# A change to a kernel

A Trainium2 kernel in raw Bass. Each change is traced through the code before it is run; then its result is given, and at the end why.

## The inputs

From the reference program:

~~~python
kernel_name = 'mk_vit_tower_cls_d2_tok_img768_r4_f3ec01'
~~~

The reference program's inputs, by name, type and shape:

~~~text
x: float32 [16, 3, 96, 96]
cls_tok: float32 [1, 1, 192]
L0_tok_W_proj: float32 [192, 768]
L0_tok_b_proj: float32 [192]
L0_attn_w_qkv: float32 [576, 192]
L0_attn_b_qkv: float32 [576]
L0_attn_w_proj: float32 [192, 192]
L0_attn_b_proj: float32 [192]
L0_ffn_gate_w: float32 [192, 4]
L0_ffn_gate_b: float32 [4]
L0_ffn_gate_center: float32 [4]
L0_ffn_w1: float32 [4, 192, 768]
L0_ffn_b1: float32 [4, 768]
L0_ffn_w2: float32 [4, 768, 192]
L0_ffn_b2: float32 [4, 192]
L1_attn_w_qkv: float32 [192, 576]
L1_attn_w_proj: float32 [192, 192]
L1_attn_b_proj: float32 [192]
L1_ffn_scale: float32 [192]
L1_ffn_gate_w: float32 [16, 192]
L1_ffn_gate_b: float32 [16]
L1_ffn_w1: float32 [16, 192, 384]
L1_ffn_b1: float32 [16, 384]
L1_ffn_w2: float32 [16, 192, 192]
L1_ffn_b2: float32 [16, 192]
~~~

## The kernel

This version passes the check below. Parts that the changes do not touch are left out, as marked.

~~~python
from contextlib import ExitStack
import concourse.bass as bass
from concourse import mybir
F32 = mybir.dt.float32
F32R = mybir.dt.float32r
ALU = mybir.AluOpType
ACT = mybir.ActivationFunctionType
AX_X = mybir.AxisListType.X
P = 128
IMAGES = 16
PATCH = 16
SIDE = 6
CHANNELS = 3
EMBED = 192
REST = EMBED - P
SEQ = SIDE * SIDE + 1
TOKENS = IMAGES * SEQ
HALF = TOKENS // 2
HALF_IMAGES = IMAGES // 2
TILES = (TOKENS + P - 1) // P
LAST = TOKENS - (TILES - 1) * P
PATCH_CHUNKS = CHANNELS * PATCH * PATCH // P
HEADS = 12
HEAD = EMBED // HEADS
HEADS_A = P // HEAD
HEADS_B = HEADS - HEADS_A
TRIO = 3
TRIOS = HEADS // TRIO
VCOLS = TRIO * HEAD + TRIO
STACK = TRIO * SEQ
# ... lines 31 to 37 left out
UNITS = 3
# ... lines 39 to 44 left out
GROUPS = [[0, 1, 2], [3, 4, 5], [6, 7], [8, 9, 10], [11, 12, 13], [14, 15]]
EARLY = dict(ident=P, cos=HALF, sin=HALF, head=HEADS_A, trio=TRIO * HEAD, bqk=6, bv=2, bproj=EMBED)
# ... lines 47 to 51 left out
    at, out = 0, {}
# ... lines 53 to 56 left out
EARLY_AT, EARLY_N = places(EARLY)
# ... lines 58 to 66 left out
FFN0_N = 2 * HIDDEN0 + CHUNKS0 * EMBED
# ... lines 68 to 70 left out
def vit_tower(nc, x, w_embed, start, early, late, mult, att0, att1, ffn0, ffn1, v_dram, out):
    ctx = ExitStack()
    with ctx:
# ... lines 74 to 82 left out
        def keep(name, shape, dtype=F32):
# ... lines 84 to 89 left out
        def placed(at, *tensors):
            out_ = []
            for name, shape, dtype in tensors:
                t, at = here(name, shape, dtype, at)
                out_.append(t)
            return out_
# ... lines 96 to 99 left out
        x_hi = keep("x_hi", [P, TOKENS], F32R)
        x_lo = keep("x_lo", [P, TOKENS], F32R)
        x_rest = keep("x_rest", [P, TOKENS], F32R)
        ce = keep("ce", [P, EARLY_N])
# ... lines 104 to 131 left out
        r_split = region(2 * 2 * FFN0_N * 4)
        r_att_w = region(2 * ATT0_N * 4)
        r_att_raw = region(ATT0_N * 4)
# ... lines 135 to 137 left out
        vb = keep("vb", [STACK, IMAGES, TRIOS, VCOLS])
# ... lines 139 to 148 left out
        (a0,) = placed(r_att_w, ("a0", [P, 2, ATT0_N], F32R))
        (a1,) = placed(r_att_w, ("a1", [P, 2, ATT1_N], F32R))
        (f0_raw,) = placed(r_raw, ("f0_raw", [P, 2, FFN0_N], F32))
        (f1_raw,) = placed(r_raw, ("f1_raw", [P, 2, FFN1_N], F32))
        (f0,) = placed(r_split, ("f0", [P, 2, 2, FFN0_N], F32R))
        (f1,) = placed(r_split, ("f1", [P, 2, 2, FFN1_N], F32R))
        up1, down1 = f1[:, :, :, 0:UP1_N], f1[:, :, :, UP1_N:]
        turn1, turn2 = placed(r_work, ("turn1", [P, TOKENS], F32), ("turn2", [P, TOKENS], F32))
        o_sb, k_a, k_b, kb_a, kb_b, probs, probs_t, o_div, o_max = placed(
            r_work, ("o_sb", [SEQ, IMAGES, EMBED], F32), ("k_a", [P, TOKENS], F32), ("k_b", [REST, TOKENS], F32),
            ("kb_a", [P, IMAGES, HEADS_A, SEQ], F32), ("kb_b", [REST, IMAGES, HEADS_B, SEQ], F32),
# ... lines 160 to 172 stand in the diff
        def cut(tensor, at, name):
            return tensor[:, at[name][0]:at[name][1]]
        ident = cut(ce, EARLY_AT, "ident")
        def rows_of(t):
            return P if t < TILES - 1 else LAST
        def halves(ap):
            return ap.rearrange("p (a c) -> p a c", a=2)
        def token_out(t):
            return ps[0:rows_of(t), t // 2, (t % 2) * EMBED:(t % 2 + 1) * EMBED]
        last_out = ps[0:LAST, 2, 0:EMBED]
        def bank_of(tensor, k):
            if k == 2:
                return tensor[0:LAST, TILES - 1, :]
# ... lines 186 to 191 stand in the diff
                    (x_rest[:, s], 1, 0), (x_rest[:, s], 1, 1)]
        wraw_in = [sem(f"wraw_in{c}") for c in range(2)]
        early_in, late_in, mult_in, att0_in, att1_in = (
            sem(s) for s in ("early_in", "late_in", "mult_in", "att0_in", "att1_in"))
        px_in = [sem(f"px_in{c}") for c in range(PATCH_CHUNKS)]
# ... lines 197 to 202 left out
        att_hi_ready, att_lo_ready, att1_hi_ready = sem("att_hi_ready"), sem("att_lo_ready"), sem("att1_hi_ready")
# ... lines 204 to 207 left out
        n_scaled = sem("n_scaled")
        y_ready, z_ready, shift_ready = sem("y_ready"), sem("z_ready"), sem("shift_ready")
        spread2_ready, factor_ready, sums_done = sem("spread2_ready"), sem("factor_ready"), sem("sums_done")
        turned, x_hi_ready, x_lo_ready = sem("turned"), sem("x_hi_ready"), sem("x_lo_ready")
        A = []
# ... lines 213 to 219 stand in the diff
        gate0_done, s0_raw, s0_ready, top0_ready, pick0_ready, left0_ready, chosen_ready = (
            sem(s) for s in ("gate0_done", "s0_raw", "s0_ready", "top0_ready", "pick0_ready", "left0_ready", "chosen_ready"))
        f0_hi_ready, f0_lo_ready, up0_done, hid0_ready, hid0_hi_ready, hid0_lo_ready, down0_done, y0_added, b2_added = (
            sem(s) for s in ("f0_hi_ready", "f0_lo_ready", "up0_done", "hid0_ready", "hid0_hi_ready",
                             "hid0_lo_ready", "down0_done", "y0_added", "b2_added"))
# ... lines 225 to 236 left out
        def _(sp):
            for c in range(PATCH_CHUNKS):
                if c < 2:
                    cols = W_PARTS[c]
                    sp.dma_start(w_raw[:, cols, :], w_embed[:, cols, :]).then_inc(wraw_in[c], 16)
                sp.dma_start(px_raw[:, c, :], x[c]).then_inc(px_in[c], 16)
            sp.dma_start(a0_raw[:], att0).then_inc(att0_in, 16)
            sp.dma_start(start_rows[:], start).then_inc(start_in, 16)
# ... lines 245 to 277 stand in the diff
                    sp.dma_start(f1_raw[:, q, :], ffn1[bass.ds(i * 2 + q, 1)].rearrange("a p c -> (a p) c")
                                 ).then_inc(f1_in[q], 16)
            for k in range(2):
                sp.wait_ge(result_ready, k + 1)
                sp.dma_start(out[k * 2 * P:(k + 1) * 2 * P, :].rearrange("(t p) c -> p t c", p=P), n[:, 2 * k:2 * k + 2, :]
                             ).then_inc(out_done, 16)
            sp.wait_ge(result_ready, 3)
            sp.dma_start(out[4 * P:TOKENS, :], n[0:LAST, 4, :]).then_inc(out_done, 16)
            sp.wait_ge(out_done, 48)
        @block.gpsimd
        def _(pool):
            def power(stage):
                for k, (lo, hi) in enumerate(PARTS):
                    if stage == 3:
                        pool.wait_ge(spread2_ready, k + 1)
                        pool.tensor_tensor(factor[:, lo:hi], spread2[:, lo:hi], minus_half[:, lo:hi], ALU.pow).then_inc(factor_ready, 1)
                    pool.wait_ge(spread_ready, len(PARTS) * stage + k + 1)
                    pool.tensor_tensor(rstd[:, lo:hi], spread[:, lo:hi], minus_half[:, lo:hi], ALU.pow).then_inc(rstd_ready, 1)
# ... lines 296 to 299 left out
            def keys_rest(layer):
                s = A[layer]
                pool.wait_ge(s["k_ready"], 2)
                for b in range(0, IMAGES, HALF_IMAGES):
                    kk = k_b[:, b * SEQ:(b + HALF_IMAGES) * SEQ].rearrange("p (b k) -> p b k", k=SEQ)
                    pool.tensor_tensor(
# ... lines 306 to 309 left out
                        ALU.mult).then_inc(s["keys_pool"], 1)
            def split(raw, hi, lo, hi_sem, hi_count, lo_sem):
                pool.tensor_tensor(hi, raw, one[:, 0:1].broadcast_to(list(raw.shape)), ALU.mult).then_inc(hi_sem, 1)
                pool.wait_ge(hi_sem, hi_count)
                pool.tensor_tensor(lo, raw, hi.bitcast(F32), ALU.subtract).then_inc(lo_sem, 1)
# ... lines 315 to 322 left out
            trio = cut(ce, EARLY_AT, "trio")[0:STACK].rearrange("p (j d) -> p j d", d=HEAD)[:, :, 0:1]
            pool.tensor_copy(vb[:, :, :, TRIO * HEAD:].rearrange("p b g j -> p (b g) j"),
                             trio.rearrange("p j d -> p d j").broadcast_to([STACK, IMAGES * TRIOS, TRIO])
# ... lines 326 to 328 left out
            bias_rows(0, cut(ce, EARLY_AT, "bproj"))
            keys_rest(0)
            pool.wait_ge(mult_hi_ready, 1)
            pool.tensor_tensor(cm_lo[:], cm_raw[:, 0:MULT_SPLIT], cm_hi[:, 0:MULT_SPLIT].bitcast(F32),
                               ALU.subtract).then_inc(mult_lo_ready, 1)
            for e in range(EXPERTS0):
# ... lines 335 to 340 stand in the diff
                if e == 1:
                    power(1)
            pool.wait_ge(att1_in, 16)
            pool.wait_ge(A[0]["proj_done"], 3)
            split(a1_raw[:], a1[:, 0, :], a1[:, 1, :], att1_hi_ready, 1, att_lo_ready)
            power(2)
            bias_rows(2, cut(cl, LATE_AT, "bproj1"))
            keys_rest(1)
            pool.wait_ge(down0_done, EXPERTS0 * CHUNKS0)
            def split_pair(q, i):
# ... lines 351 to 353 left out
                    pool.wait_ge(lin_done, i * (2 * UNITS) + UNITS * (q - 1))
                split(f1_raw[:, q, 0:UP1_N], up1[:, q, 0, :], up1[:, q, 1, :], up1_hi,
                      q + 1 if first else i * 2 + (q + 1), up1_lo)
                if not first:
                    pool.wait_ge(down1_done, i * (2 * UNITS) + UNITS * (q - 1))
# ... lines 359 to 364 stand in the diff
            pool.tensor_tensor(h[:], h[:], y[:], ALU.add).then_inc(h_biased, 1)
            with pool.Fori(1, PAIRS // 2) as i:
                split_pair(0, i)
                split_pair(1, i)
        @block.tensor
        def _(pe):
            def mm(o, lhs, rhs, start, stop):
                return pe.matmul(o, lhs, rhs, start=start, stop=stop, skip_group_check=True)
            def stay_busy(products, bank=7):
                for _ in range(products):
                    mm(ps[:, bank, 0:EMBED], one[:, 0:1].broadcast_to([P, P]), one[:, 0:1].broadcast_to([P, EMBED]), True, True)
            def turn_rows(stage):
# ... lines 377 to 379 left out
                for lo, hi, bank in ((0, 3, 3), (3, TILES, 4)):
                    for t in range(lo, hi):
# ... lines 382 to 391 left out
                        rest = pe.transpose(ps[0:REST, bank + 2, at:at + m], n[0:m, t, P:EMBED], ident[0:m, 0:m])
                    rest.then_inc(turned, 1)
            def features_ready(stage, hf, k):
                if k == 0:
                    pe.wait_ge(x_hi_ready, 4 * stage + 1 + 2 * hf)
                if k == 2:
                    pe.wait_ge(x_lo_ready, 4 * stage + 1 + 2 * hf)
                if k == 3:
                    pe.wait_ge(x_lo_ready, 4 * stage + 2 + 2 * hf)
            def rows_product(w, chunk_at, ready, signal):
                for t in range(TILES):
# ... lines 403 to 405 left out
                    for k, (stat, c, part) in enumerate(passes):
                        at = chunk_at[c]
                        last = mm(token_out(t), stat, w[:, part, at:at + EMBED], k == 0, k == len(passes) - 1)
                    if t % 2 or t == TILES - 1:
                        last.then_inc(signal, 1)
            def attention(layer, w, chunk, units):
                s = A[layer]
                stage = 2 * layer
                pe.wait_ge(att_lo_ready, layer + 1)
                def queries_keys(u, hf):
                    if u >= 2 and hf == 0:
                        pe.wait_ge(s["k_ready"] if layer else s["qk_read"], u - 1)
                    for k, (mov, c, part) in enumerate(features(hf * HALF, HALF)):
                        if u == 0:
                            if k == 0:
                                pe.wait_ge(x_lo_ready, 4 * stage + 1 + 2 * hf)
                            features_ready(stage, hf, k)
# ... lines 423 to 443 stand in the diff
                    bank = 3 + g % 2
                    if g in (0, len(GROUPS) // 2):
                        hf = int(g > 0)
                        pe.wait_ge(s["q_ready"], 6 + 2 * hf)
                        pe.wait_ge(s["keys_act"], HEADS_A * (1 + hf))
                        pe.wait_ge(s["keys_pool"], 1 + hf)
                    if g == 1:
                        pe.wait_ge(s["q_ready"], 8)
                    if g >= 2:
                        pe.wait_ge(s["s_read"], g - 1)
# ... lines 454 to 456 left out
                    for j, b in enumerate(group):
                        last = j == len(group) - 1
                        mm(ps[0:m, bank, 0:HEADS_A * SEQ], qz_a[:, b, 0:m],
                           kb_a[:, b, :, :].rearrange("p h k -> p (h k)"), not layer and j == 0, last)
                        done = mm(ps[0:m, bank, HEADS_A * SEQ:HEADS * SEQ], qz_b[:, b, 0:m],
                                  kb_b[:, b, :, :].rearrange("p h k -> p (h k)"), False, last)
                    done.then_inc(s["s_done"], 1)
                def turn_probs(g):
                    m = SEQ * len(GROUPS[g])
                    pe.wait_ge(s["p_ready"], g + 1)
                    if g >= 2:
                        pe.wait_ge(s["pt_ready"], g - 1)
                    for r in range(TRIOS):
                        last = pe.transpose(ps[0:STACK, 5 + g % 2, r * STACK:r * STACK + m],
                                            probs[0:m, g % 2, r * TRIO:(r + 1) * TRIO, :].rearrange("p h k -> p (h k)"),
# ... lines 472 to 478 stand in the diff
                    if g >= 2:
                        pe.wait_ge(s["o_ready"], g - 1)
                    for j, b in enumerate(GROUPS[g]):
                        bank, at = OUT_BANKS[g % 2][j // 2], (j % 2) * TRIOS * VCOLS
                        for r in range(TRIOS):
                            last = mm(ps[0:SEQ, bank, at + r * VCOLS:at + (r + 1) * VCOLS],
                                      probs_t[:, g % 2, r, j * SEQ:(j + 1) * SEQ], vb[:, b, r, :], True, True)
                    last.then_inc(s["o_done"], 1)
                def turn_outputs(k):
                    hf, rest = divmod(k, 2)
                    m, cols = (REST, slice(P, EMBED)) if rest else (P, slice(0, P))
                    if k == 0:
                        pe.wait_ge(s["o_ready"], len(GROUPS) // 2)
                    if k == 2:
                        pe.wait_ge(s["o_ready"], len(GROUPS))
                    pe.wait_ge(s["pt_ready"] if rest else s["s_read"], len(GROUPS) - 1 + hf)
                    for i in range(HALF_IMAGES):
                        last = pe.transpose(ps[0:m, 3 + 2 * rest + hf, i * SEQ:(i + 1) * SEQ],
                                            o_sb[:, hf * HALF_IMAGES + i, cols], ident[0:SEQ, 0:SEQ])
                    last.then_inc(s["ot_done"], 1)
                groups = len(GROUPS)
# ... lines 500 to 505 stand in the diff
                        turn_probs(g - 1)
                    if g == groups + 1:
                        turn_outputs(1)
                    if g >= 2:
# ... lines 510 to 514 left out
            def gates(stage, name, experts):
                pe.wait_ge(mult_lo_ready, 1)
                for hf in range(2):
                    for k, (mov, c, part) in enumerate(features(hf * HALF, HALF)):
                        features_ready(stage, hf, k)
                        at = MULT_AT[name][0] + c * experts
                        last = mm(ps[0:experts, hf, 0:HALF], (cm_hi, cm_lo)[part][:, at:at + experts], mov, k == 0, k == 4)
                    last.then_inc(rows_done, 1)
            def turn_scores(layer, experts, signal):
                pe.wait_ge(rows_ready, 2 * (layer + 1))
                for t in range(TILES):
                    m = rows_of(t)
                    last = pe.transpose(ps[0:m, 7, t * experts:(t + 1) * experts], score_rows[0:experts, t * P:t * P + m],
                                        ident[0:experts, 0:experts])
                last.then_inc(signal, 1)
# ... lines 530 to 534 left out
            def down(hi, lo, w_hi, w_lo, first, stop, before=None, signal=None, tile_by_tile=False):
                passes = list(enumerate(((hi, w_hi), (hi, w_lo), (lo, w_hi))))
                order = [(t, p) for t in range(TILES) for p in passes] if signal or tile_by_tile else [(t, p) for p in passes for t in range(TILES)]
                for t, (k, (stat, w)) in order:
                    if before:
                        before(t, k)
                    last = mm(token_out(t), stat[:, t * P:t * P + rows_of(t)], w,
                              first and k == 0 and t % 2 == 0, stop and k == 2)
                    if signal and k == 2 and t % 2:
                        last.then_inc(signal, 1)
# ... lines 545 to 547 left out
            for c in range(PATCH_CHUNKS):
# ... lines 549 to 556 left out
                last = down(px_hi[:, c, :], px_lo[:, c, :], w_split[:, 0, c, :], w_split[:, 1, c, :], c == 0, c == PATCH_CHUNKS - 1,
                            before=chunk_ready, signal=embed_done if c == PATCH_CHUNKS - 1 else None)
            last.then_inc(embed_done, 1)
# ... lines 560 to 563 left out
            def up0(u):
# ... lines 565 to 569 left out
                for hf in range(2):
                    for k, (mov, ch, part) in enumerate(features(hf * HALF, HALF)):
                        at = ch * HIDDEN0 + c * P
                        last = mm(ps[:, 3 + 2 * (u % 2) + hf, 0:HALF], f0[:, e % 2, part, at:at + P], mov, k == 0, k == 4)
                last.then_inc(up0_done, 1)
# ... lines 575 to 593 left out
            def turn_gates():
                pe.wait_ge(gate_ready, 1)
                for t in range(TILES):
                    m = rows_of(t)
                    last = pe.transpose(ps[0:EXPERTS1, t // 4, (t % 4) * P:(t % 4) * P + m], gate[0:m, t, :], ident[0:m, 0:m])
# ... lines 599 to 610 left out
            def up1_unit(q, col, bank, signal, between=None):
                for hf in range(2):
                    if hf and between:
                        between()
                    for k, (mov, ch, part) in enumerate(features(hf * HALF, HALF)):
                        at = ch * 2 * UNITS * P + col * P
                        last = mm(ps[:, bank + hf, 0:HALF], up1[:, q, part, at:at + P], mov, k == 0, k == 4)
                last.then_inc(signal, 1)
# ... lines 619 to 624 left out
            def two_pairs(i):
                first = isinstance(i, int)
                for slot in range(2 * UNITS):
                    q, u = divmod(slot, UNITS)
                    unit = i * (2 * UNITS) + slot
                    pair = i * 2 + q
                    if u == 0:
                        pe.wait_ge(up1_lo, pair + 1)
# ... lines 633 to 655 left out
                    if not (first and slot < UNITS):
                        if u == 0:
                            pe.wait_ge(down1_lo, pair)
# ... lines 659 to 664 left out
            for u in range(1, UNITS):
                hi, at = hid1_hi[:, UNITS + u, :], u * EMBED
# ... lines 667 to 673 left out
            for u in range(1, UNITS):
                lo, at, stop = hid1_lo[:, UNITS + u, :], u * EMBED, u == UNITS - 1
                if u == 1:
                    pe.wait_ge(hid1_lo_ready, UNITS * PAIRS - 1)
                for t in range(TILES):
                    if stop and t in (0, 2):
                        pe.wait_ge(last_lo, t // 2 + 1)
                    last = mm(token_out(t), lo[:, t * P:t * P + rows_of(t)], down1[:, 1, 0, at:at + EMBED], False, stop)
                    if stop and t % 2:
                        last.then_inc(sums_done, 1)
                last.then_inc(down1_done, 1)
        @block.scalar
        def _(act):
            def copy(o, i):
                return act.activation(o, i, ACT.Copy)
            def load_table(function):
                act.activation(table_sink[:], one[:], function)
            def feature_hi(stage):
                for k, (bank, lo, hi) in enumerate(TURNED):
                    act.wait_ge(turned, 4 * stage + k + 1)
                    m, dst = (REST, x_rest) if k % 2 else (P, x_hi)
                    copy(dst[0:m, lo:hi], ps[0:m, bank, 0:hi - lo]).then_inc(x_hi_ready, 1)
            def attention(layer):
                s = A[layer]
# ... lines 698 to 709 stand in the diff
                                   ACT.Copy, scale=ce[:, EARLY_AT["head"][0] + hd:EARLY_AT["head"][0] + hd + 1]).then_inc(s["keys_act"], 1)
                def soften(g):
                    m = SEQ * len(GROUPS[g])
                    act.wait_ge(s["s_read"], g + 1)
                    act.activation(probs[0:m, g % 2], probs[0:m, g % 2], ACT.Exp, scale=SCALE).then_inc(s["p_ready"], 1)
                def keep_turned(g):
                    m = SEQ * len(GROUPS[g])
                    act.wait_ge(s["pt_done"], g + 1)
                    if g >= 2:
                        act.wait_ge(s["o_done"], g - 1)
                    copy(probs_t[:, g % 2, :, 0:m],
                         ps[0:STACK, 5 + g % 2, 0:TRIOS * STACK].rearrange("p (r c) -> p r c", c=STACK)[:, :, 0:m]
                         ).then_inc(s["pt_ready"], 1)
# ... lines 723 to 727 left out
                for k in range(4):
                    hf, rest = divmod(k, 2)
# ... lines 730 to 733 left out
                    if layer:
                        copy(dst, src).then_inc(s["ot_hi"], 1)
                    else:
                        at = EARLY_AT["bv"][0] + rest
                        act.activation(dst, src, ACT.Identity, bias=ce[0:m, at:at + 1]).then_inc(s["ot_hi"], 1)
            def keep_rows(layer, experts):
                for hf in range(2):
                    act.wait_ge(rows_done, 2 * layer + hf + 1)
                    copy(score_rows[0:experts, hf * HALF:(hf + 1) * HALF], ps[0:experts, hf, 0:HALF]).then_inc(rows_ready, 1)
            for c in range(PATCH_CHUNKS):
                if c < 2:
                    act.wait_ge(wraw_in[c], 16)
                    copy(w_split[:, 0, W_PARTS[c]], w_raw[:, W_PARTS[c]]).then_inc(px_hi_ready, 1)
                act.wait_ge(px_in[c], 16)
                copy(px_hi[:, c, :], px_raw[:, c, :]).then_inc(px_hi_ready, 1)
            act.wait_ge(att0_in, 16)
            copy(a0[:, 0, :], a0_raw[:]).then_inc(att_hi_ready, 1)
            act.wait_ge(mult_in, 16)
            copy(cm_hi[:], cm_raw[:]).then_inc(mult_hi_ready, 1)
# ... lines 753 to 783 left out
            def turned_gates():
                act.wait_ge(blank_ready, 9)
                act.wait_ge(gt_done, 1)
                copy(gate_t[0:EXPERTS1, 0:4 * P], ps[0:EXPERTS1, 0, 0:4 * P]).then_inc(gt_hi, 1)
                copy(gate_t[0:EXPERTS1, 4 * P:], ps[0:EXPERTS1, 1, 0:LAST]).then_inc(gt_hi, 1)
            def two_pairs(i):
                first = isinstance(i, int)
                for slot in range(2 * UNITS):
                    q, u = divmod(slot, UNITS)
                    unit = i * (2 * UNITS) + slot
                    pair = i * 2 + q
# ... lines 795 to 844 left out
            for hf in range(2):
# ... lines 846 to 849 left out
                copy(hid1_hi[:, 2 * UNITS - 1, cols], hid1[:, 1, cols]).then_inc(last_hi, 1)
        @block.vector
        def _(dve):
            sub, add, mult = ALU.subtract, ALU.add, ALU.mult
            def tt(o, a, b, op):
                return dve.tensor_tensor(o, a, b, op)
            def norm(stage, add_bank):
# ... lines 857 to 863 left out
                def part_spread(k):
                    lo, hi = PARTS[k]
                    dve.wait_ge(moments_ready, TILES * stage + hi)
                    if stage == 3:
                        dve.tensor_scalar(spread2[:, lo:hi], var[:, lo:hi], 1.0 + EPS, EPS * EPS, mult, add).then_inc(spread2_ready, 1)
                    dve.tensor_scalar(spread[:, lo:hi], var[:, lo:hi], EPS, None, add).then_inc(spread_ready, 1)
                def scaled(t):
                    if stage == 3:
                        dve.wait_ge(late_in, 16)
                        dve.scalar_tensor_tensor(out=n[:, t, :], in0=h[:, t, :], scalar=moments[:, t, 0:1],
                                                 in1=cut(cl, LATE_AT, "scale"), op0=sub, op1=mult).then_inc(z_ready, 1)
                def row(t):
                    k = t // 2
                    if stage == 3:
# ... lines 878 to 881 left out
                        dve.tensor_scalar(n[:, t, :], n[:, t, :], factor[:, t:t + 1], None, mult).then_inc(n_ready, 1)
                    else:
                        dve.wait_ge(rstd_ready, len(PARTS) * stage + k + 1)
                        dve.tensor_scalar(n[:, t, :], h[:, t, :], moments[:, t, 0:1], rstd[:, t:t + 1], sub, mult).then_inc(n_ready, 1)
# ... lines 886 to 911 left out
                if stage == 3:
                    dve.wait_ge(rstd_ready, len(PARTS) * (stage + 1))
                    dve.scalar_tensor_tensor(out=shift[:], in0=mean, scalar=-1.0, in1=rstd[:], op0=mult, op1=mult).then_inc(shift_ready, 1)
            def feature_lo(stage):
                for k, (bank, lo, hi) in enumerate(TURNED):
                    dve.wait_ge(x_hi_ready, 4 * stage + k + 1)
                    m = REST if k % 2 else P
                    hi_part = (x_rest if k % 2 else x_hi)[0:m, lo:hi]
                    dst = x_rest[REST:P, lo:hi] if k % 2 else x_lo[:, lo:hi]
                    tt(dst, ps[0:m, bank, 0:hi - lo], hi_part.bitcast(F32), sub).then_inc(x_lo_ready, 1)
            def diagonal(qz, b, groups, each):
                whole = qz[:, b:b + groups * each, :]
                steps = [list(p) for p in whole.ap]
                return bass.AP(whole.tensor, whole.offset,
                               [steps[0], [each * STACK, groups], [STACK + SEQ, each], [1, SEQ]])
            def place(ap, b, groups, each):
                return ap[:, b * SEQ:(b + groups * each) * SEQ].rearrange("p (g j k) -> p g j k", g=groups, k=SEQ)
# ... lines 929 to 940 stand in the diff
                    def rotate(p):
                        if p == 1:
                            dve.wait_ge(s["k_ready"], 1)
                        for k, (dst, table) in enumerate(((turn1, cos), (turn2, sin))):
                            u = 2 * p + k
                            dve.wait_ge(s["qk_done"], u + 1)
                            dve.scalar_tensor_tensor(
                                out=halves(dst[:]), in0=ps[:, 3 + 2 * k:5 + 2 * k, 0:HALF],
                                scalar=ce[:, EARLY_AT["bqk"][0] + u:EARLY_AT["bqk"][0] + u + 1], in1=table,
                                op0=add, op1=mult).then_inc(s["qk_read"], 1)
# ... lines 951 to 953 left out
                    tt(k_a[:], turn1[:], turn2[:], add).then_inc(s["k_ready"], 1)
                    rotate(1)
                    tt(k_b[:], turn1[REST:P, :], turn2[REST:P, :], add).then_inc(s["k_ready"], 1)
                    for hf in range(2):
                        for b, g, e in ((hf * 8, 2, 3), (hf * 8 + 6, 1, 2)):
                            tt(diagonal(qz_b, b, g, e), place(turn1[0:REST, :], b, g, e), place(turn2[0:REST, :], b, g, e), add
                               ).then_inc(s["q_ready"], 1)
                    dve.wait_ge(s["q_ready"], 4)
                    for hf in range(2):
                        part = slice(hf * HALF, (hf + 1) * HALF)
                        for k, (dst, table) in enumerate(((turn1, cos), (turn2, sin))):
                            at = EARLY_AT["bqk"][0] + 4 + k
                            dve.wait_ge(s["q_done"], 2 * hf + k + 1)
                            dve.scalar_tensor_tensor(out=dst[:, part], in0=ps[:, 3 + 2 * k + hf, 0:HALF], scalar=ce[:, at:at + 1],
                                                     in1=table[:, hf, :], op0=add, op1=mult).then_inc(s["q_read"], 1)
                        dve.wait_ge(s["q_read"], 2 * hf + 2)
                        for b, g, e in ((hf * 8, 2, 3), (hf * 8 + 6, 1, 2)):
                            tt(diagonal(qz_a, b, g, e), place(turn1[:], b, g, e), place(turn2[:], b, g, e), add
                               ).then_inc(s["q_ready"], 1)
                else:
# ... lines 974 to 977 left out
                    for hf in range(2):
                        for b, g, e in ((0, 2, 3), (6, 1, 2)):
                            dve.tensor_copy(diagonal(qz_b, hf * 8 + b, g, e), place(ps[0:REST, 5 + hf, 0:HALF], b, g, e)
                                            ).then_inc(s["q_ready"], 1)
                    for hf in range(2):
                        dve.wait_ge(s["q_done"], hf + 1)
                        for b, g, e in ((0, 2, 3), (6, 1, 2)):
                            dve.tensor_copy(diagonal(qz_a, hf * 8 + b, g, e), place(ps[:, 3 + hf, 0:HALF], b, g, e)
                                            ).then_inc(s["q_ready"], 1)
                def center(g):
                    m = SEQ * len(GROUPS[g])
                    sc = ps[0:m, 3 + g % 2, 0:HEADS * SEQ].rearrange("p (h k) -> p h k", k=SEQ)
                    dve.wait_ge(s["s_done"], g + 1)
                    dve.tensor_reduce(o_max[0:m, g % 2, :], sc, AX_X, ALU.max).then_inc(s["max_ready"], 1)
                    dve.wait_ge(s["max_ready"], g + 1)
                    if g >= 2:
                        dve.wait_ge(s["pt_done"], g - 1)
                    tt(probs[0:m, g % 2], sc, o_max[0:m, g % 2, :].unsqueeze(2).broadcast_to([m, HEADS, SEQ]), sub
                       ).then_inc(s["s_read"], 1)
                def divide(g):
# ... lines 998 to 1002 left out
                    for k, (j, cnt) in enumerate(parts):
                        o = ps[0:SEQ, OUT_BANKS[g % 2][k], 0:cnt * TRIOS * VCOLS].rearrange("p (r c) -> p r c", c=VCOLS)
                        ins = dve.reciprocal(o_div[:, j:j + cnt].rearrange("p b r t -> p (b r) t"), o[:, :, TRIO * HEAD:])
                    ins.then_inc(s["div_ready"], 1)
                    dve.wait_ge(s["div_ready"], g + 1)
                    for k, (j, cnt) in enumerate(parts):
                        o = ps[0:SEQ, OUT_BANKS[g % 2][k], 0:cnt * TRIOS * VCOLS].rearrange("p (r c) -> p r c", c=VCOLS)
                        b = group[0] + j
                        ins = tt(o_sb[:, b:b + cnt, :].rearrange("p b (r t d) -> p (b r) t d", t=TRIO, d=HEAD),
                                 o[:, :, 0:TRIO * HEAD].rearrange("p r (t d) -> p r t d", d=HEAD),
# ... lines 1013 to 1024 stand in the diff
                    hf, rest = divmod(k, 2)
                    dve.wait_ge(s["ot_hi"], k + 1)
                    m = REST if rest else P
                    cols = slice(hf * HALF, (hf + 1) * HALF)
                    src = ps[0:m, 3 + 2 * rest + hf, 0:HALF]
                    hi_part = (x_rest if rest else x_hi)[0:m, cols].bitcast(F32)
                    dst = x_rest[REST:P, cols] if rest else x_lo[:, cols]
                    if layer:
                        tt(dst, src, hi_part, sub).then_inc(s["ot_lo"], 1)
# ... lines 1034 to 1037 left out
            def add_output(layer):
                def add_bank(k):
                    if k == 0:
                        dve.wait_ge(h_biased, layer + 1)
                    dve.wait_ge(A[layer]["proj_done"], k + 1)
                    tt(bank_of(h, k), bank_sums(k), bank_of(h, k), add).then_inc(h_ready, 1)
                return add_bank
            dve.memset(h[:, TILES - 1, :], 0.0).then_inc(h_blank, 1)
            for c in range(PATCH_CHUNKS):
                if c < 2:
                    dve.wait_ge(px_hi_ready, 2 * c + 1)
                    tt(w_split[:, 1, W_PARTS[c]], w_raw[:, W_PARTS[c]], w_split[:, 0, W_PARTS[c]].bitcast(F32), sub).then_inc(px_lo_ready, 1)
                dve.wait_ge(px_hi_ready, c + min(c, 1) + 2)
                tt(px_lo[:, c, :], px_raw[:, c, :], px_hi[:, c, :].bitcast(F32), sub).then_inc(px_lo_ready, 1)
            dve.wait_ge(att_hi_ready, 1)
            tt(a0[:, 1, :], a0_raw[:], a0[:, 0, :].bitcast(F32), sub).then_inc(att_lo_ready, 1)
            dve.wait_ge(start_in, 16)
            dve.wait_ge(h_blank, 1)
            def add_start(k):
                dve.wait_ge(embed_done, k + 1)
                tt(bank_of(h, k), bank_sums(k), bank_of(start_rows, k), add).then_inc(h_ready, 1)
# ... lines 1059 to 1063 left out
            def shifted(raw, experts, dst, bias, sem_):
                for lo, hi, m in ((0, 4, P), (4, 5, LAST)):
                    tt(dst[0:m, lo:hi, 0:experts], raw[0:m, lo * experts:hi * experts].rearrange("p (t e) -> p t e", e=experts),
                       bias[0:m].unsqueeze(1).broadcast_to([m, hi - lo, experts]), add).then_inc(sem_, 1)
# ... lines 1068 to 1077 left out
            def choose():
# ... lines 1079 to 1082 left out
                tt(s0[:, :, 0:EXPERTS0], s0[:, :, 0:EXPERTS0],
                   cut(cl, LATE_AT, "center").unsqueeze(1).broadcast_to([P, TILES, EXPERTS0]), sub).then_inc(s0_ready, 1)
                first_ones(s0, pick0, s0_left, 1, s0_ready, 1, top0_ready, pick0_ready, left0_ready)
                tt(chosen[:], s0_left[:, :, 0:EXPERTS0], s0[:, :, 0:EXPERTS0], ALU.not_equal).then_inc(chosen_ready, 1)
# ... lines 1087 to 1091 left out
            def hidden0_lo(u):
                dve.wait_ge(hid0_hi_ready, u + 1)
                tt(hid0_lo[:, u % 4, :], hid0[:, u % 2, :], hid0_hi[:, u % 4, :].bitcast(F32), sub).then_inc(hid0_lo_ready, 1)
            b2 = cut(cl, LATE_AT, "b2").rearrange("p (e c) -> p e c", c=EMBED)
            def add_bias(e):
                dve.wait_ge(chosen_ready, 1)
                dve.wait_ge(h_biased, 1)
                for t in range(TILES):
# ... lines 1100 to 1102 left out
                    dve.scalar_tensor_tensor(out=h[0:m, t, :], in0=b2[0:m, e, :], scalar=chosen[0:m, t, e:e + 1],
                                             in1=h[0:m, t, :], op0=mult, op1=add).then_inc(b2_added, 1)
# ... lines 1105 to 1158 left out
            def clip(slot, count):
                dve.wait_ge(lin_read, count)
                part = lin[:, slot % 2, :]
                dve.tensor_scalar(part, part, LIMIT + 1.0, 1.0 - LIMIT, ALU.min, ALU.max).then_inc(lin_ready, 1)
            def hidden(slot, count):
# ... lines 1164 to 1166 left out
                tt(prod[:], lin[:, slot % 2, :], act1[:, slot % 2, :], mult).then_inc(prod_ready, 1)
                dve.wait_ge(prod_ready, count)
            def weigh(slot, pair):
                q, u = divmod(slot, UNITS)
                dve.wait_ge(bc_ready, pair * 4 + (2 if u == 0 else 4))
                tt(hid1[:, slot % 2, :], prod[:], gate_bc[:, (0, 1, 2 + q)[u], :], mult).then_inc(hid1_ready, 1)
            def hidden_lo(slot, count):
                dve.wait_ge(hid1_hi_ready, count)
                tt(hid1_lo[:, slot, :], hid1[:, slot % 2, :], hid1_hi[:, slot, :].bitcast(F32), sub).then_inc(hid1_lo_ready, 1)
# ... lines 1176 to 1210 left out
            for cols in parts:
                tt(prod[:, cols], lin[:, 1, cols], act1[:, 1, cols], mult).then_inc(last_prod, 1)
            dve.wait_ge(bc_ready, 4 * PAIRS)
            for hf, cols in enumerate(parts):
                dve.wait_ge(last_prod, hf + 1)
                tt(hid1[:, 1, cols], prod[:, cols], gate_bc[:, 3, cols], mult).then_inc(last_hid, 1)
            hidden_lo(slot - 1, units - 1)
            for hf, cols in enumerate(parts):
                dve.wait_ge(last_hi, hf + 1)
                tt(hid1_lo[:, slot, cols], hid1[:, 1, cols], hid1_hi[:, slot, cols].bitcast(F32), sub).then_inc(last_lo, 1)
            dve.wait_ge(h_biased, 3)
            for k in range(3):
# ... lines 1223 to 1226 left out
                tt(bank_of(n, k), bank_sums(k), bank_of(h, k), add).then_inc(result_ready, 1)
TURNED = [(3, 0, 3 * P), (5, 0, 3 * P), (4, 3 * P, TOKENS), (6, 3 * P, TOKENS)]
OUT_BANKS = [(7, 0), (1, 2)]
BUSY_AT_START = 6
BUSY = [12, 5, 9, 8]
# ... lines 1232 to 1238 stand in the diff
           L0_ffn_w2, L0_ffn_b2, L1_attn_w_qkv, L1_attn_w_proj, L1_attn_b_proj, L1_ffn_scale,
           L1_ffn_gate_w, L1_ffn_gate_b, L1_ffn_w1, L1_ffn_b1, L1_ffn_w2, L1_ffn_b2):
    import numpy as np
    import concourse.bacc as bacc
    from concourse.bass_utils import run_bass_kernel_spmd
# ... lines 1244 to 1263 left out
    cos, sin = (np.tile(t, (P // HEAD, HALF_IMAGES)) for t in (cos, sin))
    part = np.arange(P)
    head = (part[:, None] // HEAD == np.arange(HEADS_A)[None, :]).astype(f32)
    trio = (part[:, None] // SEQ == np.arange(TRIO * HEAD)[None, :] // HEAD).astype(f32)
    turn = np.arange(EMBED).reshape(HEADS, 2, HEAD // 2)[:, ::-1].reshape(-1)
    w_qkv, b_qkv = arr["L0_attn_w_qkv"], arr["L0_attn_b_qkv"]
    q0, k0 = np.arange(P), EMBED + np.arange(P)
# ... lines 1271 to 1277 stand in the diff
    bv = np.stack([bv[:P], np.concatenate([bv[P:], bv[P:]])], axis=1)
    att0 = np.concatenate([chunked(w_qkv.T[:, cols0]).reshape(P, -1),
                           chunked(arr["L0_attn_w_proj"].T).reshape(P, -1)], axis=1)
    cols1 = np.concatenate([k0, rest, q0, v_cols])
    att1 = np.concatenate([chunked(arr["L1_attn_w_qkv"][:, cols1]).reshape(P, -1),
                           chunked(arr["L1_attn_w_proj"]).reshape(P, -1)], axis=1)
    early = np.concatenate([np.eye(P, dtype=f32), cos, sin, head, trio, bqk, bv,
                            rows(arr["L0_attn_b_proj"])], axis=1)
    ffn0 = np.stack([
        np.concatenate([chunked(arr["L0_ffn_w1"][e]).reshape(P, -1),
# ... lines 1288 to 1292 left out
        for lo in (0, EMBED):
            out_ += [a[..., lo:lo + P], b[..., lo:lo + P], a[..., lo + P:lo + EMBED], b[..., lo + P:lo + EMBED]]
        return np.concatenate(out_, axis=-1)
# ... lines 1296 to 1315 left out
    mult = np.concatenate([chunked(arr["L0_ffn_gate_w"]).reshape(P, -1), chunked(arr["L1_ffn_gate_w"].T).reshape(P, -1),
# ... lines 1317 to 1322 left out
    v_dram = nc.dram_tensor("values_by_rows", (TOKENS, EMBED), F32, kind="Internal").ap()
    vit_tower(nc, v_dram=v_dram, out=out, **args)
    r = run_bass_kernel_spmd(nc, [{f"in_{k}": v for k, v in given.items()}], core_ids=[0])
    return r.results[0]["out_0"].reshape(IMAGES, SEQ, EMBED)
~~~

## The check

Each version is built for the chip and then run in the instruction-level simulator with its race detector on. The run must end, and the outputs must be finite and agree with the reference within bounds. A version can fail by a data race, a semaphore race, a deadlock, NaN or inf, wrong values, a read of memory that it has not written, or a refusal by the build. The simulator fills memory that was never written with NaN and refuses most reads of bytes that still belong to an earlier tile.

## Change 1, to the kernel above

~~~diff
--- before.py
+++ after.py
@@ -160,13 +160,14 @@
             ("probs", [STACK, 2, HEADS, SEQ], F32), ("probs_t", [STACK, 2, TRIOS, STACK], F32),
             ("o_div", [SEQ, 3, TRIOS, TRIO], F32),
             ("o_max", [STACK, 2, HEADS], F32))
-        v_rows, v3 = placed(r_att_raw, ("v_rows", [P, TILES, EMBED], F32), ("v3", [STACK, IMAGES, TRIOS * HEAD], F32))
         hid0, hid0_hi, hid0_lo = placed(r_work, ("hid0", [P, 2, TOKENS], F32),
                                         ("hid0_hi", [P, 4, TOKENS], F32R), ("hid0_lo", [P, 4, TOKENS], F32R))
         glu, act1, lin, prod, hid1, hid1_hi, hid1_lo = placed(
             r_work, ("glu", [P, 2, TOKENS], F32), ("act1", [P, 2, TOKENS], F32),
             ("lin", [P, 2, TOKENS], F32), ("prod", [P, TOKENS], F32), ("hid1", [P, 2, TOKENS], F32),
             ("hid1_hi", [P, 2 * UNITS, TOKENS], F32R), ("hid1_lo", [P, 2 * UNITS, TOKENS], F32R))
+        thrice = placed(r_split + 2 * 2 * FFN0_N * 4 - 3 * TRIO * TOKENS * 4,
+                        *[(f"thrice_{part}", [P, IMAGES, TRIO, SEQ], F32R) for part in ("hi", "lo", "rest")])
         (gate_bc,) = placed(r_att_w, ("gate_bc", [P, 4, TOKENS], F32))
         assert peak[0] <= nc.sbuf_usable_end, peak[0] - nc.sbuf_usable_end
         ps = ctx.enter_context(nc.psum_tensor("ps", [P, 8, 512], F32))
@@ -186,6 +187,12 @@
             return tensor[:, 2 * k:2 * k + 2, :].rearrange("p t c -> p (t c)")
         def bank_sums(k):
             return last_out if k == 2 else ps[:, k, 0:2 * EMBED]
+        def three_times(k):
+            whole = (x_hi, x_lo, x_rest)[k][:].bitcast(F32).rearrange("p (b k) -> p b k", k=SEQ)
+            return thrice[k][:], whole.unsqueeze(2).broadcast_to([P, IMAGES, TRIO, SEQ])
+        def thrice_features(b):
+            hi, lo, rest = (t[:, b, :, :].rearrange("p j k -> p (j k)") for t in thrice)
+            return [(hi, 0, 0), (hi, 0, 1), (lo, 0, 0), (rest, 1, 0), (rest, 1, 1)]
         def features(lo, size):
             s = slice(lo, lo + size)
             return [(x_hi[:, s], 0, 0), (x_hi[:, s], 0, 1), (x_lo[:, s], 0, 0),
@@ -213,7 +220,7 @@
         for layer in range(2):
             A.append({s: sem(f"{s}{layer}") for s in (
                 "qk_done", "qk_read", "q_done", "q_read", "k_ready", "q_ready", "keys_act", "keys_pool",
-                "v_done", "v_kept", "v_stored", "v_back", "v_ready", "s_done", "max_ready", "s_read", "p_ready", "pt_done", "pt_ready",
+                "x_thrice", "v_done", "v_ready", "s_done", "max_ready", "s_read", "p_ready", "pt_done", "pt_ready",
                 "o_done", "div_ready", "o_ready", "ot_done", "ot_hi", "ot_lo", "proj_done")})
         last_added = sem("last_added")
         rows_done, rows_ready = sem("rows_done"), sem("rows_ready")
@@ -245,33 +252,18 @@
             sp.dma_start(ce[:], early).then_inc(early_in, 16)
             sp.dma_start(cm_raw[:], mult).then_inc(mult_in, 16)
             sp.dma_start(cl[:], late).then_inc(late_in, 16)
-            def values_about(s):
-                for k in range(3):
-                    sp.wait_ge(s["v_kept"], k + 1)
-                    if k < 2:
-                        sp.dma_start(v_dram[2 * k * P:2 * (k + 1) * P, :].rearrange("(t p) c -> p t c", p=P),
-                                     v_rows[:, 2 * k:2 * k + 2, :]).then_inc(s["v_stored"], 16)
-                    else:
-                        sp.dma_start(v_dram[4 * P:TOKENS, :], v_rows[0:LAST, 4, :]).then_inc(s["v_stored"], 16)
-                sp.wait_ge(s["v_stored"], 48)
-                for j in range(TRIO):
-                    sp.dma_start(v3[j * SEQ:(j + 1) * SEQ], v_dram[:, j * TRIOS * HEAD:(j + 1) * TRIOS * HEAD]
-                                 .rearrange("(b k) c -> k b c", k=SEQ)).then_inc(s["v_back"], 16)
             for e in range(EXPERTS0):
                 if e == 0:
                     sp.wait_ge(px_lo_ready, PATCH_CHUNKS + 2)
                 if e >= 2:
                     sp.wait_ge(f0_lo_ready, e - 1)
                 sp.dma_start(f0_raw[:, e % 2, :], ffn0[e]).then_inc(f0_in[e % 2], 16)
-                if e == 0:
-                    values_about(A[0])
                 if e == 2:
-                    sp.wait_ge(A[0]["v_ready"], HALF_IMAGES)
+                    sp.wait_ge(att_lo_ready, 1)
                     sp.dma_start(a1_raw[:], att1).then_inc(att1_in, 16)
             sp.wait_ge(f0_lo_ready, EXPERTS0)
             for q in range(2):
                 sp.dma_start(f1_raw[:, q, :], ffn1[q]).then_inc(f1_in[q], 16)
-            values_about(A[1])
             with sp.Fori(1, PAIRS // 2) as i:
                 for q in range(2):
                     sp.wait_ge(down1_lo, i * 2 + (q - 1))
@@ -335,6 +327,9 @@
                 pool.wait_ge(f0_in[e % 2], 16 * (e // 2 + 1))
                 if e == 0:
                     pool.wait_ge(embed_done, 3)
+                    pool.wait_ge(A[0]["q_ready"], 8)
+                if e == 1:
+                    pool.wait_ge(A[0]["v_done"], IMAGES // 2)
                 if e >= 2:
                     pool.wait_ge(down0_done, CHUNKS0 * (e - 1))
                 split(f0_raw[:, e % 2, :], f0[:, e % 2, 0, :], f0[:, e % 2, 1, :], f0_hi_ready, e + 1, f0_lo_ready)
@@ -359,6 +354,7 @@
                 split(f1_raw[:, q, UP1_N:], down1[:, q, 0, :], down1[:, q, 1, :], down1_hi,
                       q + 1 if first else i * 2 + (q + 1), down1_lo)
             split_pair(0, 0)
+            pool.wait_ge(A[1]["v_done"], IMAGES // 2)
             split_pair(1, 0)
             power(3)
             pool.wait_ge(y_ready, TILES)
@@ -423,21 +419,31 @@
                         at = c * chunk + u * P
                         last = mm(ps[:, 3 + 2 * (u % 2) + hf, 0:HALF], w[:, part, at:at + P], mov, k == 0, k == 4)
                     return last
-                def make_values():
-                    for t in range(TILES):
-                        for k, (stat, c, part) in enumerate(features(t * P, rows_of(t))):
+                def make_values(pair):
+                    if pair == 0:
+                        pe.wait_ge(s["x_thrice"], 3)
+                    if pair >= len(VALUE_BANKS):
+                        pe.wait_ge(s["v_ready"], pair - len(VALUE_BANKS) + 1)
+                    bank = VALUE_BANKS[pair % len(VALUE_BANKS)]
+                    for j in range(2):
+                        for k, (stat, c, part) in enumerate(thrice_features(2 * pair + j)):
                             at = c * chunk + units * P
-                            last = mm(token_out(t), stat, w[:, part, at:at + EMBED], k == 0, k == 4)
-                        if t % 2 or t == TILES - 1:
-                            last.then_inc(s["v_done"], 1)
+                            last = mm(ps[0:STACK, bank, j * EMBED:(j + 1) * EMBED],
+                                      stat, w[:, part, at:at + EMBED], k == 0, k == 4)
+                    last.then_inc(s["v_done"], 1)
                 first_q = QK[layer].index("q")
                 for u in range(first_q):
                     queries_keys(u, 0)
                     queries_keys(u, 1).then_inc(s["qk_done"], 1)
-                make_values()
+                if layer == 0:
+                    for pair in range(len(VALUE_BANKS)):
+                        make_values(pair)
                 for hf in range(2):
                     for u in range(first_q, units):
                         queries_keys(u, hf).then_inc(s["q_done"], 1)
+                if layer:
+                    for pair in range(len(VALUE_BANKS)):
+                        make_values(pair)
                 def scores(g):
                     group = GROUPS[g]
                     m = SEQ * len(group)
@@ -472,7 +478,8 @@
                                             ident[0:m, 0:m])
                     last.then_inc(s["pt_done"], 1)
                 def values(g):
-                    pe.wait_ge(s["v_ready"], GROUPS[g][-1] // 2 + 1)
+                    if g == 0:
+                        pe.wait_ge(s["v_ready"], IMAGES // 2)
                     if g == 0:
                         pe.wait_ge(ones_ready, 1)
                     pe.wait_ge(s["pt_ready"], g + 1)
@@ -500,6 +507,9 @@
                 for g in range(groups + 2):
                     if g < groups:
                         scores(g)
+                    if g < 2:
+                        make_values(2 * g + len(VALUE_BANKS))
+                        make_values(2 * g + len(VALUE_BANKS) + 1)
                     if g == groups:
                         turn_outputs(0)
                     if 1 <= g <= groups:
@@ -698,12 +708,12 @@
                 if layer == 0:
                     act.wait_ge(att_lo_ready, 1)
                 load_table(ACT.Exp)
+                if layer == 0:
+                    act.wait_ge(x_lo_ready, 4)
+                    for k in range(3):
+                        copy(*three_times(k)).then_inc(s["x_thrice"], 1)
                 act.wait_ge(s["k_ready"], 1)
                 for k in range(2 * HEADS_A):
-                    if k == KEYS_FIRST[layer]:
-                        for bank in range(3):
-                            act.wait_ge(s["v_done"], bank + 1)
-                            copy(bank_of(v_rows, bank), bank_sums(bank)).then_inc(s["v_kept"], 1)
                     hf, hd = divmod(k, HEADS_A)
                     images = slice(hf * HALF_IMAGES, (hf + 1) * HALF_IMAGES)
                     act.activation(kb_a[:, images, hd, :], k_a[:, hf * HALF:(hf + 1) * HALF].rearrange("p (b k) -> p b k", k=SEQ),
@@ -929,12 +939,11 @@
             def attention(layer):
                 s = A[layer]
                 def spread_values(i):
-                    trio = cut(ce, EARLY_AT, "trio")[0:STACK].rearrange("p (j d) -> p j d", d=HEAD)
-                    shape = [STACK, 2 * TRIOS, TRIO, HEAD]
-                    dve.wait_ge(s["v_back"], 48)
-                    tt(vb[:, 2 * i:2 * i + 2, :, 0:TRIO * HEAD].rearrange("p b g (j d) -> p (b g) j d", d=HEAD),
-                       v3[:, 2 * i:2 * i + 2, :].rearrange("p b (g d) -> p (b g) d", d=HEAD).unsqueeze(2).broadcast_to(shape),
-                       trio.unsqueeze(1).broadcast_to(shape), mult).then_inc(s["v_ready"], 1)
+                    trio = cut(ce, EARLY_AT, "trio")[0:STACK].unsqueeze(1).broadcast_to([STACK, 2 * TRIOS, TRIO * HEAD])
+                    dve.wait_ge(s["v_done"], i + 1)
+                    tt(vb[:, 2 * i:2 * i + 2, :, 0:TRIO * HEAD].rearrange("p b g c -> p (b g) c"),
+                       ps[0:STACK, VALUE_BANKS[i % len(VALUE_BANKS)], 0:2 * EMBED].rearrange("p (x c) -> p x c", c=TRIO * HEAD),
+                       trio, mult).then_inc(s["v_ready"], 1)
                 if layer == 0:
                     cos = cut(ce, EARLY_AT, "cos").unsqueeze(1).broadcast_to([P, 2, HALF])
                     sin = cut(ce, EARLY_AT, "sin").unsqueeze(1).broadcast_to([P, 2, HALF])
@@ -1013,12 +1022,18 @@
                                  o_div[:, j:j + cnt].rearrange("p b r t -> p (b r) t").unsqueeze(3)
                                  .broadcast_to([SEQ, cnt * TRIOS, TRIO, HEAD]), mult)
                     ins.then_inc(s["o_ready"], 1)
+                if layer:
+                    dve.wait_ge(x_lo_ready, 4 * 2 + 4)
+                    for k in range(3):
+                        dve.tensor_copy(*three_times(k)).then_inc(s["x_thrice"], 1)
+                for i in range(len(VALUE_BANKS)):
+                    spread_values(i)
                 for g in range(len(GROUPS) + 2):
                     if g < len(GROUPS):
                         center(g)
-                    if 1 <= g <= HALF_IMAGES // 2:
-                        spread_values(2 * g - 2)
-                        spread_values(2 * g - 1)
+                    if g < 2:
+                        spread_values(2 * g + len(VALUE_BANKS))
+                        spread_values(2 * g + len(VALUE_BANKS) + 1)
                     if g >= 2:
                         divide(g - 2)
                 for k in range(4):
@@ -1232,7 +1247,7 @@
 BUSY_BEFORE_OUTPUTS = 4
 W_PARTS = [slice(0, 1), slice(1, PATCH_CHUNKS)]
 PARTS = [(0, 2), (2, 4), (4, TILES)]
-KEYS_FIRST = [HEADS_A - 2, HEADS_A - 2]
+VALUE_BANKS = [0, 1, 2, 7]
 GATE_ROWS = 32 + EXPERTS1
 def kernel(x, cls_tok, L0_tok_W_proj, L0_tok_b_proj, L0_attn_w_qkv, L0_attn_b_qkv, L0_attn_w_proj,
            L0_attn_b_proj, L0_ffn_gate_w, L0_ffn_gate_b, L0_ffn_gate_center, L0_ffn_w1, L0_ffn_b1,
@@ -1271,7 +1286,7 @@
     rest = np.concatenate([np.arange(P, EMBED), EMBED + np.arange(P, EMBED)])
     t2 = np.concatenate([turn, EMBED + turn])
     units0 = [k0, t2[k0], rest, t2[rest], q0, t2[q0]]
-    v_cols = 2 * EMBED + np.arange(EMBED).reshape(TRIOS, TRIO, HEAD).transpose(1, 0, 2).reshape(-1)
+    v_cols = 2 * EMBED + np.arange(EMBED)
     cols0 = np.concatenate(units0 + [v_cols])
     bqk = np.stack([b_qkv[u] for u in units0], axis=1)
     bv = b_qkv[2 * EMBED:]
~~~

### Trace

1. Hunks in order.
- Placement: `v_rows` and `v3` leave `r_att_raw`; three F32R tensors `thrice` go at the end of `r_split`.
- Helpers: `three_times`, `thrice_features`.
- Semaphores: `v_kept`, `v_stored`, `v_back` go; `x_thrice` arrives.
- sync: the DRAM round trip goes; the `a1_raw` load waits on `att_lo_ready`.
- gpsimd: waits on `q_ready` 8 and `v_done` 8 before the `f0` splits, and on `A[1]["v_done"]` 8 before `split_pair(1, 0)`.
- tensor: `make_values(pair)` writes banks 0, 1, 2, 7; `values` waits for all of `v_ready`.
- scalar: thrice copies in layer 0; the value copies go.
- vector: thrice copies in layer 1; `spread_values` reads PSUM.
- Host: `v_cols` in natural order.

2. Sizes. TOKENS = 16*37 = 592, STACK = 111. One `thrice` tensor is 3*592*4 = 7104 bytes, three are 21312. Does it touch `f0[:, 0]`? The start is 2*2*FFN0_N*4 - 21312. HIDDEN0 is in a left-out line. If it is 4*192 = 768 with CHUNKS0 = 6, FFN0_N = 1536 + 1152 = 2688, half of the region is 21504, and the start is 21696, past that half. The guard at e == 1 matches that layout.

3. `f1` on the same region. `at = ch * 2 * UNITS * P + col * P` gives 2*6*128 = 1536 columns, UP1_N is two more, 1538, the down part is 3*192 = 576, so FFN1_N = 2114. `f1[:, 0]` takes bytes 0..16912, `f1[:, 1]` 16912..33824. Under step 2's size only `f1[:, 1]` meets `thrice` at 21696. `pool.wait_ge(A[1]["v_done"], IMAGES // 2)` stands in front of `split_pair(1, 0)`, and the last reader of `thrice` is pair 7, whose increment is the eighth.

4. Layer 0 writers of the region. gpsimd's e = 1 split waits for `v_done` 8, so all layer 0 reads are over. The scalar copies wait `x_lo_ready` 4, which follows `feature_lo(0)`, the norm of h, and `embed_done` 3; any patch operands there are spent. In layer 1 vector writes after `x_lo_ready` 12, which depends on h after all expert products, so `f0` has been read.

5. Sources of `thrice`. Layer 0: x_lo_ready 4 means each `feature_lo` part done, each after its `x_hi_ready`; `x_rest` has both partition halves (0:64 from scalar, 64:128 from vector). Nothing is unwritten. Layer 1: vector reads its own `x_lo` writes; the Trainium skill's VectorE page warns that same-engine read-after-write needs a semaphore, and `dve.wait_ge(x_lo_ready, 4 * 2 + 4)` supplies it. Later overwrites of `x_hi` come after `ot_done`, which follows PE's `x_thrice` wait.

6. Operand shapes. `whole.unsqueeze(2)` is [128,16,1,37], broadcast to [128,16,3,37], three free dims, into a tensor of the same shape. The output is F32R, written by copies, as matmul operands already are. The stationary `t[:, b]` is [128,111], contiguous; moving is 192 columns of `w`; out is `ps[0:111, bank, j*192:(j+1)*192]`, at most column 384 of 512. An odd stationary count in F32R is new among printed F32R products; the Trainium skill does not say that it is refused, which leaves some doubt.

7. Accumulation bits. For j = 0, k == 0 starts and k == 4 stops; j = 1 then starts in the same bank. Its start clears bits, not data, and j = 0's group is finished, so its sum stays.

8. PE order, layer 0. Units 0..3, then pairs 0..3: pair 0 waits `x_thrice` 3, from scalar, which needs only `att_lo_ready` and `x_lo_ready`. Pairs 0..3 need no `v_ready`. Then q units. Then g = 0: scores(0), pair 4 (bank 0, `v_ready` 1), pair 5 (bank 1, 2). g = 1: scores(1), pair 6 (bank 2, 3), pair 7 (bank 7, 4). values(0) comes at g = 2.

9. Vector order. After the q parts, `spread_values` 0..3 on `v_done` 1..4; center(0), 4, 5; center(1), 6, 7. PE's pairs 4..7 need only `v_ready` 1..4, all given before center(0). No cycle. scores(1) needs `q_ready` 8, given before the spreads.

10. Do `OUT_BANKS` collide? values(0) writes banks 7 and 0; `pe.wait_ge(s["v_ready"], IMAGES // 2)` waits for all eight spreads. This closes banks 1 and 2 for g = 1 also, and covers every `vb` image.

11. Banks before the values. Banks 0..2 held the embedding sums or the expert sums, both read by vector before the norm that makes x. Bank 7 held scores of the gate, read before choosing experts. `stay_busy` also writes bank 7; its call sites are left out, and a call between pair 3 or 7 and its spread would be harmful. No printed line in `attention` has one in that interval; the remainder is unseen.

12. Layer 1. PE issues the q units, `q_done`, then pairs 0..3 on `x_thrice`. Vector waits `q_done`, then copies `thrice`. No wait points backwards. gpsimd has issued `keys_rest(1)` before its new wait, so scores(0) and scores(1) can run and reach pair 7.

13. gpsimd layer 0. `keys_rest(0)` precedes the `q_ready` 8 wait; q_ready gets 4 + 4 increments without any `f0`. `v_done` 8 at e == 1 needs `keys_pool` 1, already issued. `power(1)` comes later and serves the next norm.

14. Meaning. Output partition is j*37 + k, column 48g + 16j' + d for head 3g + j'. `trio` keeps j == j'. The output view `vb[:, 2i:2i+2, :, 0:48]` becomes [111,8,48] with step 51 (4*51 per image merges), PSUM view [111,8,48], mask [111,8,48]. With natural `v_cols`, trio r holds heads 3r..3r+2, as `probs[..., r*3:(r+1)*3]` does. `bv` was natural already. One PSUM input and one SBUF input are legal for vector.

15. `vb` in layer 1 is overwritten after layer 0's `o_done`, waited for by `divide`. The ones columns 48..50 are untouched.

16. sync, removed block. The `a1_raw` load now waits `att_lo_ready` 1: scalar read `a0_raw` before `att_hi_ready`, vector before `att_lo_ready`, and `v3` is gone. The load of `f0_raw[:, 1]` now follows e = 0 at once, behind only `px_lo_ready` PATCH_CHUNKS + 2. That covers all readers of `px_raw` and `w_raw`. Whether anything else, such as `start_rows`, shares that place is in left-out lines; no printed line places it there.

17. Names: `KEYS_FIRST`, `v_rows`, `v3` and `values_about` have no remaining printed use; `v_dram` stays as an unused argument.

18. Weighing. Every printed chain closes. The riskiest new access is `thrice` over `f0[:, 1]` and `f1[:, 1]`, closed by the two `v_done` waits in gpsimd; the residue is the hidden layout, hidden `stay_busy` calls and the odd F32R stationary width. The forecast is a pass.

Verdict before the run: it passes the check (chance of passing: 77 in 100).

### Result

The version passed the check.

## Why change 1 passed

A near version failed with a data race:

~~~text
PsumBankConflict: PSUM bank conflict (core 0): PE WRITE(ps) and the earlier DVE READ(ps) both use PSUM bank 7, partitions 0-31, and nothing orders them: the earlier instruction is DVE instruction #65 and engine PE is only synchronized with DVE instructions through #63.
Prior Instruction I-3204 : DVE TensorTensor wait:S[v_done0]>=8 out=[dt.float32@vb_85_set+2856:[[3264, 111], [51, 8], [1, 48]]] in=[dt.float32@ps_set+3584:[[4096, 111], [1, 384]], dt.float32@ce_54_set+728:[[976, 111], [0, 8], [1, 48]]] op=AluOpType.mult  update:S[v_ready0]++1
[cut]
~~~

From that version to this one:

~~~diff
--- before.py
+++ after.py
@@ -479,5 +479,6 @@
                     last.then_inc(s["pt_done"], 1)
                 def values(g):
-                    pe.wait_ge(s["v_ready"], GROUPS[g][-1] // 2 + 1)
+                    if g == 0:
+                        pe.wait_ge(s["v_ready"], IMAGES // 2)
                     if g == 0:
                         pe.wait_ge(ones_ready, 1)
~~~

The weakest place is bank 7. `VALUE_BANKS = [0, 1, 2, 7]` makes pair 7 (images 14 and 15) use it, and `OUT_BANKS[0]` is `(7, 0)`, so `values(0)` writes it too. In this version `pe.wait_ge(s["v_ready"], IMAGES // 2)` holds the first `values` until all 8 spreads have read PSUM.

The near version waited for `GROUPS[g][-1] // 2 + 1`, which is 2 at g = 0. That covers the `vb` images but not the banks. Its other waits reach `center(1)`, through `p_ready` 2 in `turn_probs(1)`. Vector then runs `spread_values(6)` and `spread_values(7)`. The message fits exactly: PE knows DVE through #63, likely `center(1)`, and #65 is the read with `S[v_done0]>=8`. Its offset 3584 = 7*512 is bank 7, and 2856 = 14*204 is image 14. The PE write is likely `values(0)`; the message does not print it.

Before change 1 the same short wait was safe: every `v_ready` followed `v_back` 48, hence the scalar copies out of banks 0 to 2, and the spreads read `v3` in SBUF.

The deciding rule is the PSUM page's and the message's: two engines on one bank and quadrant must be ordered. By that page the near version would risk a collision error on trn2 (not run).

The trace in hindsight. The forecast was right. Step 10 decided it: it set `OUT_BANKS` against the value banks and closed banks 7 and 0, then 1 and 2, with the wait for all eight spreads. Steps 8 and 9 give the order that makes pair 7 the last reader of bank 7.

Steps 2, 3 and 4 rest on a guessed HIDDEN0 and an unprinted region layout, step 11 on unseen `stay_busy` calls, and step 16 on the unseen place of `start_rows`. The pass settles these for the build and the race detector, as well as step 6's doubt about a stationary width of 111 in F32R. It does not settle them for the chip (not run).

To carry over. When a product moves into PSUM banks that a later stage also writes, check that the later stage's first wait covers the last read of each shared bank, not only the data that stage consumes.
